# Building the subject weight table on chip (row spread on the tensor engine, residual added once) and one uniform loop with pre-credited semaphores

A Trainium2 kernel in raw Bass, reviewed for correctness before it was run.

## The reference

~~~python
import numpy as np
import jax
import jax.numpy as jnp
def _softmax(x, axis=-1):
    return jax.nn.softmax(x, axis=axis)
def _gelu(x):
    return jax.nn.gelu(x, approximate=True)
def _silu(x):
    return jax.nn.silu(x)
def _sigmoid(x):
    return jax.nn.sigmoid(x)
def _layernorm(x, axis=-1, eps=1e-05):
    m = jnp.mean(x, axis=axis, keepdims=True)
    v = jnp.var(x, axis=axis, keepdims=True)
    return (x - m) / jnp.sqrt(v + eps)
def _scatter_add(tgt, idx, src, axis=0):
    return tgt.at[idx].add(src)
def _segment_sum(src, seg, n):
    return jax.ops.segment_sum(src, seg, n)
kernel_name = 'mk_cond_resid_d1_seqx_r2_3a2dba'
def setup_inputs(seed: int=0):
    np.random.seed(seed)
    _w = jnp.asarray
    def _rec_inputs():
        import jax
        import jax.numpy as jnp
        _rk = jax.random.key(seed)
        x = -7.109e-05 + 0.9999 * jax.random.normal(jax.random.fold_in(_rk, 1), (128, 128, 1024), jnp.float32)
        _lenS = 128 - jax.random.randint(jax.random.fold_in(_rk, 7), (128,), 0, max(1, 128 // 4) + 1, jnp.int32)
        _lenS2 = 128 - jax.random.randint(jax.random.fold_in(_rk, 8), (128,), 0, max(1, 128 // 4) + 1, jnp.int32)
        itok_B_0_7 = jax.random.randint(jax.random.fold_in(_rk, 11), (128,), 0, 8, jnp.int32)
        return (x, itok_B_0_7)
    x, itok_B_0_7 = _rec_inputs()
    def _L0_cond_setup():
        import jax, jax.numpy as jnp
        import numpy as np
        B, C, D, T, N_SUBJECTS = (128, 128, 128, 1024, 8)
        key = jax.random.key(seed)
        kx, ks, kw = jax.random.split(key, 3)
        x = jax.random.normal(kx, (B, C, T), dtype=jnp.float32)
        subjects = jax.random.randint(ks, (B,), 0, N_SUBJECTS, dtype=jnp.int64)
        weights = jax.random.normal(kw, (N_SUBJECTS, C, D), dtype=jnp.float32) * (1.0 / C ** 0.5)
        return {'x': x, 'subjects': subjects, 'weights': weights}
    _L0_cond_all = _L0_cond_setup()
    _L0_cond_in = {k: v for k, v in _L0_cond_all.items() if k in ('weights',)}
    del _L0_cond_all
    return {'x': x, 'itok_B_0_7': itok_B_0_7, 'L0_cond_weights': _L0_cond_in['weights']}
def reference(x, itok_B_0_7, L0_cond_weights):
    import jax
    import jax.numpy as jnp
    def _L0_cond_ref(x, subjects, weights):
        import jax, jax.numpy as jnp
        import numpy as np
        B, C, D, T, N_SUBJECTS = (128, 128, 128, 1024, 8)
        w = weights[subjects]
        out = jnp.einsum('bct,bcd->bdt', x, w)
        return out
    x = x + _L0_cond_ref(x, itok_B_0_7, L0_cond_weights)
    return x
_drawn_inputs = setup_inputs
def setup_inputs(seed=0):
    import zlib
    import numpy as np
    out = dict(_drawn_inputs(seed))
    spreads = {}
    factors = {}
    for name, (base, spread) in spreads.items():
        noise = np.random.default_rng([zlib.crc32(name.encode()), seed]).standard_normal(out[name].shape)
        drawn = base * np.exp(spread * noise) if base else spread * noise
        out[name] = jnp.asarray(drawn.astype(out[name].dtype))
    for name, factor in factors.items():
        out[name] = (out[name] * factor).astype(out[name].dtype)
    return out
~~~

## The kernel before

This version passed the check below.

~~~python
from contextlib import ExitStack
import concourse.bass as bass
from concourse import mybir
ALU = mybir.AluOpType
F32 = mybir.dt.float32
I32 = mybir.dt.int32
TILES_PER_TURN = 8
PSUM_BUFS = 2
SELECT_BUFS = 4
BANK = 512
DMA = 16
HALF = 64
def subject_mix_kernel(nc: bass.Bass, x: bass.AP, subjects: bass.AP, weights: bass.AP, out: bass.AP):
    samples, channels, times = x.shape
    n_subjects, _, mixed = weights.shape
    row = 2 * times
    tiles = samples // 2
    turns = tiles // TILES_PER_TURN
    banks = times // BANK
    wide = 2 * mixed
    assert channels == mixed == 2 * HALF and banks * BANK == times
    assert turns * TILES_PER_TURN == tiles and TILES_PER_TURN % SELECT_BUFS == 0
    x_rows = x.rearrange("b (q e) t -> (b q) (e t)", e=2)
    out_rows = out.rearrange("b (q e) t -> (b q) (e t)", e=2)
    w_rows = weights.rearrange("n (q e) d -> q n (e d)", e=2)
    with ExitStack() as ctx:
        def sem(name):
            return ctx.enter_context(nc.semaphore(name))
        x_ring = ctx.enter_context(nc.sbuf_tensor("x_ring", [channels, TILES_PER_TURN, row], F32))
        out_ring = ctx.enter_context(nc.sbuf_tensor("out_ring", [channels, TILES_PER_TURN, row], F32))
        table = ctx.enter_context(nc.sbuf_tensor("table", [channels, n_subjects, wide], F32))
        ones = ctx.enter_context(nc.sbuf_tensor("ones", [channels, wide], F32))
        unit = ctx.enter_context(nc.sbuf_tensor("unit", [channels, wide], F32))
        selected = ctx.enter_context(nc.sbuf_tensor("selected", [channels, SELECT_BUFS, wide], F32))
        subject_row = ctx.enter_context(nc.sbuf_tensor("subject_row", [1, samples], I32))
        products = ctx.enter_context(nc.psum_tensor("products", [mixed, PSUM_BUFS, 2, times], F32))
        subjects_loaded = sem("subjects_loaded")
        table_loaded = sem("table_loaded")
        ones_ready = sem("ones_ready")
        unit_ready = sem("unit_ready")
        weights_selected = sem("weights_selected")
        x_loaded = [sem(f"x_loaded{s}") for s in range(TILES_PER_TURN)]
        stored = [sem(f"stored{s}") for s in range(TILES_PER_TURN)]
        product_ready = sem("product_ready")
        even_drained = sem("even_drained")
        odd_drained = sem("odd_drained")
        block = ctx.enter_context(nc.Block())
        @block.sync
        def _(sp):
            for g in range(2):
                sp.dma_start(table[g * HALF:(g + 1) * HALF], w_rows).then_inc(table_loaded, DMA)
            for s in range(TILES_PER_TURN):
                sp.dma_start(x_ring[:, s], x_rows[s * channels:(s + 1) * channels, :]).then_inc(x_loaded[s], DMA)
            def go_round(turn, last=False):
                for s in range(TILES_PER_TURN):
                    tile = turn * TILES_PER_TURN + s
                    sp.wait_ge(even_drained, 2 * tile + 2)
                    sp.wait_ge(odd_drained, 2 * tile + 2)
                    sp.dma_start(out_rows[bass.ds(tile * channels, channels), :],
                                 out_ring[:, s]).then_inc(stored[s], DMA)
                    if not last:
                        sp.dma_start(x_ring[:, s], x_rows[bass.ds((tile + TILES_PER_TURN) * channels, channels), :]
                                     ).then_inc(x_loaded[s], DMA)
            with sp.Fori(0, turns - 1) as turn:
                go_round(turn)
            go_round(turns - 1, last=True)
            for s in range(TILES_PER_TURN):
                sp.wait_ge(stored[s], turns * DMA)
        @block.gpsimd
        def _(pool):
            nc.gpsimd.memset(ones[:], 1.0).then_inc(ones_ready, 1)
            pool.wait_ge(ones_ready, 1)
            for g in range(2):
                part = slice(g * HALF, (g + 1) * HALF)
                nc.gpsimd.affine_select(unit[part, :], ones[part, :], [[128, 2], [-128, 2], [-1, HALF]],
                                        ALU.is_equal, 0.0, base=0, channel_multiplier=1).then_inc(unit_ready, 1)
            pool.wait_ge(unit_ready, 2)
            pool.wait_ge(subjects_loaded, DMA)
            pool.wait_ge(table_loaded, 2 * DMA)
            def go_round(turn, first=False):
                for s in range(TILES_PER_TURN):
                    k = s % SELECT_BUFS
                    tile = turn * TILES_PER_TURN + s
                    for g in range(2):
                        part = slice(g * HALF, (g + 1) * HALF)
                        subject = pool.value_load(subject_row[0:1, bass.ds(2 * tile + g, 1)],
                                                  min_val=0, max_val=n_subjects - 1)
                        if g == 0 and (not first or s >= SELECT_BUFS):
                            pool.wait_ge(product_ready, tile - SELECT_BUFS + 1)
                        picked = table[part, bass.ds(subject, 1), :].rearrange(
                            "p n (e m b) -> p (n e) b m", e=2, b=2)
                        nc.gpsimd.tensor_tensor(
                            selected[part, k, :].rearrange("p (e b m) -> p e b m", e=2, b=2), picked,
                            unit[part, :].rearrange("p (e b m) -> p e b m", e=2, b=2),
                            ALU.add).then_inc(weights_selected, 1)
            go_round(0, first=True)
            with pool.Fori(1, turns) as turn:
                go_round(turn)
        @block.tensor
        def _(pe):
            def go_round(turn, first=False):
                for s in range(TILES_PER_TURN):
                    tile = turn * TILES_PER_TURN + s
                    k, b = s % SELECT_BUFS, s % PSUM_BUFS
                    pe.wait_ge(x_loaded[s], turn * DMA + DMA)
                    pe.wait_ge(weights_selected, 2 * tile + 2)
                    if not first or s >= PSUM_BUFS:
                        pe.wait_ge(even_drained, 2 * (tile - PSUM_BUFS) + 2)
                        pe.wait_ge(odd_drained, 2 * (tile - PSUM_BUFS) + 2)
                    for n in range(banks):
                        for e in range(2):
                            for g in range(2):
                                part = slice(g * HALF, (g + 1) * HALF)
                                last = nc.tensor.matmul(
                                    products[:, b, g, n * BANK:(n + 1) * BANK],
                                    selected[part, k, e * mixed:(e + 1) * mixed],
                                    x_ring[part, s, e * times + n * BANK:e * times + (n + 1) * BANK],
                                    start=(e == 0), stop=(e == 1))
                    last.then_inc(product_ready, 1)
            go_round(0, first=True)
            with pe.Fori(1, turns) as turn:
                go_round(turn)
        @block.vector
        def _(dve):
            def go_round(turn, first=False):
                for s in range(TILES_PER_TURN):
                    tile = turn * TILES_PER_TURN + s
                    dve.wait_ge(product_ready, tile + 1)
                    if not first:
                        dve.wait_ge(stored[s], turn * DMA)
                    for b in range(2):
                        nc.vector.tensor_copy(out_ring[0:HALF, s, b * times:(b + 1) * times],
                                              products[b * HALF:(b + 1) * HALF, s % PSUM_BUFS, 0, :]
                                              ).then_inc(even_drained, 1)
            go_round(0, first=True)
            with dve.Fori(1, turns) as turn:
                go_round(turn)
        @block.scalar
        def _(act):
            act.dma_start(subject_row[:], subjects.rearrange("(a b) -> a b", a=1)).then_inc(subjects_loaded, DMA)
            def go_round(turn, first=False):
                for s in range(TILES_PER_TURN):
                    tile = turn * TILES_PER_TURN + s
                    act.wait_ge(product_ready, tile + 1)
                    if not first:
                        act.wait_ge(stored[s], turn * DMA)
                    for b in range(2):
                        nc.scalar.copy(out_ring[HALF:channels, s, b * times:(b + 1) * times],
                                       products[b * HALF:(b + 1) * HALF, s % PSUM_BUFS, 1, :]
                                       ).then_inc(odd_drained, 1)
            go_round(0, first=True)
            with act.Fori(1, turns) as turn:
                go_round(turn)
def kernel(x, itok_B_0_7, L0_cond_weights):
    import numpy as np
    import concourse.bacc as bacc
    from concourse.bass_utils import run_bass_kernel_spmd
    nc = bacc.Bacc("TRN2", target_bir_lowering=False, num_devices=1)
    inputs = {"x": np.ascontiguousarray(x), "subjects": np.ascontiguousarray(itok_B_0_7),
              "weights": np.ascontiguousarray(L0_cond_weights)}
    handles = [nc.dram_tensor(name, a.shape, mybir.dt.from_np(a.dtype), kind="ExternalInput").ap()
               for name, a in inputs.items()]
    out = nc.dram_tensor("out", inputs["x"].shape, F32, kind="ExternalOutput").ap()
    subject_mix_kernel(nc, *handles, out)
    result = run_bass_kernel_spmd(nc, [inputs], core_ids=[0])
    return result.results[0]["out"]
~~~

## The change

The weight table is now built once. One DMA loads the weights by channel, a 0/1 `spread` matmul places channel `2q+e` on partition `q` of both halves, and one vector add per `e` adds the identity for the residual while it reorders the columns. The per-sample selection then becomes a plain `tensor_copy` of a contiguous table row on GpSimd. Credits given up front with `sem_inc` (`DRAINED_FREE`, `PRODUCT_FREE`) make the first turn look like every other turn, so GpSimd and the tensor engine need only a single `Fori(0, turns)`.

~~~diff
--- before.py
+++ after.py
@@ -9,36 +9,43 @@
 SELECT_BUFS = 4
 BANK = 512
 DMA = 16
 HALF = 64
+DRAINED_FREE = 2 * PSUM_BUFS
+PRODUCT_FREE = SELECT_BUFS
 def subject_mix_kernel(nc: bass.Bass, x: bass.AP, subjects: bass.AP, weights: bass.AP, out: bass.AP):
     samples, channels, times = x.shape
     n_subjects, _, mixed = weights.shape
     row = 2 * times
     tiles = samples // 2
     turns = tiles // TILES_PER_TURN
     banks = times // BANK
     wide = 2 * mixed
-    assert channels == mixed == 2 * HALF and banks * BANK == times
+    flat = n_subjects * mixed
+    assert channels == mixed == 2 * HALF and banks * BANK == times and flat == times
     assert turns * TILES_PER_TURN == tiles and TILES_PER_TURN % SELECT_BUFS == 0
     x_rows = x.rearrange("b (q e) t -> (b q) (e t)", e=2)
     out_rows = out.rearrange("b (q e) t -> (b q) (e t)", e=2)
-    w_rows = weights.rearrange("n (q e) d -> q n (e d)", e=2)
     with ExitStack() as ctx:
         def sem(name):
             return ctx.enter_context(nc.semaphore(name))
         x_ring = ctx.enter_context(nc.sbuf_tensor("x_ring", [channels, TILES_PER_TURN, row], F32))
         out_ring = ctx.enter_context(nc.sbuf_tensor("out_ring", [channels, TILES_PER_TURN, row], F32))
+        loaded = ctx.enter_context(nc.sbuf_tensor("loaded", [channels, n_subjects, mixed], F32))
         table = ctx.enter_context(nc.sbuf_tensor("table", [channels, n_subjects, wide], F32))
         ones = ctx.enter_context(nc.sbuf_tensor("ones", [channels, wide], F32))
+        spread = ctx.enter_context(nc.sbuf_tensor("spread", [channels, wide], F32))
         unit = ctx.enter_context(nc.sbuf_tensor("unit", [channels, wide], F32))
         selected = ctx.enter_context(nc.sbuf_tensor("selected", [channels, SELECT_BUFS, wide], F32))
         subject_row = ctx.enter_context(nc.sbuf_tensor("subject_row", [1, samples], I32))
         products = ctx.enter_context(nc.psum_tensor("products", [mixed, PSUM_BUFS, 2, times], F32))
         subjects_loaded = sem("subjects_loaded")
-        table_loaded = sem("table_loaded")
+        weights_loaded = sem("weights_loaded")
         ones_ready = sem("ones_ready")
+        spread_ready = sem("spread_ready")
         unit_ready = sem("unit_ready")
+        weights_spread = sem("weights_spread")
+        table_ready = sem("table_ready")
         weights_selected = sem("weights_selected")
         x_loaded = [sem(f"x_loaded{s}") for s in range(TILES_PER_TURN)]
         stored = [sem(f"stored{s}") for s in range(TILES_PER_TURN)]
         product_ready = sem("product_ready")
@@ -46,17 +53,16 @@
         odd_drained = sem("odd_drained")
         block = ctx.enter_context(nc.Block())
         @block.sync
         def _(sp):
-            for g in range(2):
-                sp.dma_start(table[g * HALF:(g + 1) * HALF], w_rows).then_inc(table_loaded, DMA)
+            sp.dma_start(loaded[:], weights.rearrange("n c d -> c n d")).then_inc(weights_loaded, DMA)
             for s in range(TILES_PER_TURN):
                 sp.dma_start(x_ring[:, s], x_rows[s * channels:(s + 1) * channels, :]).then_inc(x_loaded[s], DMA)
             def go_round(turn, last=False):
                 for s in range(TILES_PER_TURN):
                     tile = turn * TILES_PER_TURN + s
-                    sp.wait_ge(even_drained, 2 * tile + 2)
-                    sp.wait_ge(odd_drained, 2 * tile + 2)
+                    sp.wait_ge(even_drained, DRAINED_FREE + 2 * tile + 2)
+                    sp.wait_ge(odd_drained, DRAINED_FREE + 2 * tile + 2)
                     sp.dma_start(out_rows[bass.ds(tile * channels, channels), :],
                                  out_ring[:, s]).then_inc(stored[s], DMA)
                     if not last:
                         sp.dma_start(x_ring[:, s], x_rows[bass.ds((tile + TILES_PER_TURN) * channels, channels), :]
@@ -69,45 +75,47 @@
         @block.gpsimd
         def _(pool):
             nc.gpsimd.memset(ones[:], 1.0).then_inc(ones_ready, 1)
             pool.wait_ge(ones_ready, 1)
+            nc.gpsimd.affine_select(spread[:], ones[:], [[-1, 2], [0, 2], [-2, HALF]],
+                                    ALU.is_equal, 0.0, base=0, channel_multiplier=1).then_inc(spread_ready, 1)
             for g in range(2):
                 part = slice(g * HALF, (g + 1) * HALF)
-                nc.gpsimd.affine_select(unit[part, :], ones[part, :], [[128, 2], [-128, 2], [-1, HALF]],
-                                        ALU.is_equal, 0.0, base=0, channel_multiplier=1).then_inc(unit_ready, 1)
-            pool.wait_ge(unit_ready, 2)
+                nc.gpsimd.affine_select(unit[part, :], ones[part, :], [[1, 2], [-1, mixed]],
+                                        ALU.is_equal, 0.0, base=0, channel_multiplier=2).then_inc(unit_ready, 1)
             pool.wait_ge(subjects_loaded, DMA)
-            pool.wait_ge(table_loaded, 2 * DMA)
-            def go_round(turn, first=False):
+            pool.wait_ge(table_ready, 2)
+            with pool.Fori(0, turns) as turn:
                 for s in range(TILES_PER_TURN):
                     k = s % SELECT_BUFS
                     tile = turn * TILES_PER_TURN + s
                     for g in range(2):
                         part = slice(g * HALF, (g + 1) * HALF)
                         subject = pool.value_load(subject_row[0:1, bass.ds(2 * tile + g, 1)],
                                                   min_val=0, max_val=n_subjects - 1)
-                        if g == 0 and (not first or s >= SELECT_BUFS):
-                            pool.wait_ge(product_ready, tile - SELECT_BUFS + 1)
-                        picked = table[part, bass.ds(subject, 1), :].rearrange(
-                            "p n (e m b) -> p (n e) b m", e=2, b=2)
-                        nc.gpsimd.tensor_tensor(
-                            selected[part, k, :].rearrange("p (e b m) -> p e b m", e=2, b=2), picked,
-                            unit[part, :].rearrange("p (e b m) -> p e b m", e=2, b=2),
-                            ALU.add).then_inc(weights_selected, 1)
-            go_round(0, first=True)
-            with pool.Fori(1, turns) as turn:
-                go_round(turn)
+                        if g == 0:
+                            pool.wait_ge(product_ready, PRODUCT_FREE + tile - SELECT_BUFS + 1)
+                        nc.gpsimd.tensor_copy(selected[part, k:k + 1, :],
+                                              table[part, bass.ds(subject, 1), :]).then_inc(weights_selected, 1)
         @block.tensor
         def _(pe):
-            def go_round(turn, first=False):
+            pe.sem_inc(product_ready, PRODUCT_FREE)
+            pe.wait_ge(spread_ready, 1)
+            pe.wait_ge(weights_loaded, DMA)
+            for e in range(2):
+                for n in range(banks):
+                    cols = slice(n * BANK, (n + 1) * BANK)
+                    last = nc.tensor.matmul(products[:, 0, e, cols], spread[:, e * channels:(e + 1) * channels],
+                                            loaded[:].rearrange("c n d -> c (n d)")[:, cols], start=True, stop=True)
+                last.then_inc(weights_spread, 1)
+            with pe.Fori(0, turns) as turn:
                 for s in range(TILES_PER_TURN):
                     tile = turn * TILES_PER_TURN + s
                     k, b = s % SELECT_BUFS, s % PSUM_BUFS
                     pe.wait_ge(x_loaded[s], turn * DMA + DMA)
                     pe.wait_ge(weights_selected, 2 * tile + 2)
-                    if not first or s >= PSUM_BUFS:
-                        pe.wait_ge(even_drained, 2 * (tile - PSUM_BUFS) + 2)
-                        pe.wait_ge(odd_drained, 2 * (tile - PSUM_BUFS) + 2)
+                    pe.wait_ge(even_drained, DRAINED_FREE + 2 * (tile - PSUM_BUFS) + 2)
+                    pe.wait_ge(odd_drained, DRAINED_FREE + 2 * (tile - PSUM_BUFS) + 2)
                     for n in range(banks):
                         for e in range(2):
                             for g in range(2):
                                 part = slice(g * HALF, (g + 1) * HALF)
@@ -116,17 +124,24 @@
                                     selected[part, k, e * mixed:(e + 1) * mixed],
                                     x_ring[part, s, e * times + n * BANK:e * times + (n + 1) * BANK],
                                     start=(e == 0), stop=(e == 1))
                     last.then_inc(product_ready, 1)
-            go_round(0, first=True)
-            with pe.Fori(1, turns) as turn:
-                go_round(turn)
         @block.vector
         def _(dve):
+            dve.sem_inc(even_drained, DRAINED_FREE)
+            dve.wait_ge(unit_ready, 2)
+            for e in range(2):
+                dve.wait_ge(weights_spread, e + 1)
+                nc.vector.tensor_tensor(
+                    table[:, :, e * mixed:(e + 1) * mixed].rearrange("p n (b m) -> p n m b", b=2),
+                    products[:, 0, e, :].rearrange("p (n m b) -> p n m b", n=n_subjects, b=2),
+                    unit[:, e * mixed:(e + 1) * mixed].rearrange("p (m b) -> p m b", b=2).unsqueeze(1).to_broadcast(
+                        [channels, n_subjects, HALF, 2]),
+                    ALU.add).then_inc(table_ready, 1)
             def go_round(turn, first=False):
                 for s in range(TILES_PER_TURN):
                     tile = turn * TILES_PER_TURN + s
-                    dve.wait_ge(product_ready, tile + 1)
+                    dve.wait_ge(product_ready, PRODUCT_FREE + tile + 1)
                     if not first:
                         dve.wait_ge(stored[s], turn * DMA)
                     for b in range(2):
                         nc.vector.tensor_copy(out_ring[0:HALF, s, b * times:(b + 1) * times],
@@ -137,12 +152,13 @@
                 go_round(turn)
         @block.scalar
         def _(act):
             act.dma_start(subject_row[:], subjects.rearrange("(a b) -> a b", a=1)).then_inc(subjects_loaded, DMA)
+            act.sem_inc(odd_drained, DRAINED_FREE)
             def go_round(turn, first=False):
                 for s in range(TILES_PER_TURN):
                     tile = turn * TILES_PER_TURN + s
-                    act.wait_ge(product_ready, tile + 1)
+                    act.wait_ge(product_ready, PRODUCT_FREE + tile + 1)
                     if not first:
                         act.wait_ge(stored[s], turn * DMA)
                     for b in range(2):
                         nc.scalar.copy(out_ring[HALF:channels, s, b * times:(b + 1) * times],
~~~

## The check

The check is the build for the chip, then a run in the instruction-level simulator with its race detector on. The run must end, and the outputs must be finite and agree with the reference within bounds. The ways it can end:

A. it passes
B. a data race: two accesses to the same memory (SBUF, PSUM or DRAM) that nothing orders, a PSUM bank conflict among them
C. a semaphore race: a wait that different increments can meet, or an increment or clear that is not ordered with a wait and can change what the wait sees
D. deadlock or hang: instructions wait on each other for ever, whether the build finds the cycle, the simulator stops, or the run times out
E. NaN or inf turns up in an output or on the way
F. wrong values: finite, but they differ from the reference by more than the check allows
G. a read of memory that was never written or still holds another tile's data, or an access out of bounds
H. the build refuses the kernel: no space, an operand or instruction that the hardware rules do not allow, or a check of the builder such as low-precision accumulation
I. the chip stops the program with an error

## The review, before the run

**PSUM reuse between setup and loop (highest risk).** The spread matmuls write `products[:, 0, e, cols]`, which is banks 0-1 for e=0 and banks 2-3 for e=1. Tile 0 writes the same banks.
- Between the two phases, PE waits `weights_selected >= 2`. Those increments come from Pool copies issued after `pool.wait_ge(table_ready, 2)`, and `table_ready` reaches 2 only when both vector adds have finished reading. The chain is closed.
- During setup DVE reads banks 0-1 after `weights_spread >= 1` while PE writes banks 2-3, so no bank is shared.
- `last.then_inc` sits on the second matmul of each e. Matmuls complete in order, so it covers both banks.

**Credits.**
- `product_ready` starts at 4. Pool waits for `4 + tile - 4 + 1 = tile + 1`. Tiles 0-3 pass on the credit. Tile 4 needs 5, which is tile 0's product, the last reader of slot k=0.
- `even_drained` and `odd_drained` start at 4. PE waits for `2*tile + 2`: tile 0 needs 2, tile 1 needs 4, and tile 2 needs 6, which is both drains of tile 0.
- SP waits for `4 + 2*tile + 2` and DVE/ACT wait for `4 + tile + 1`. All waits on the credited semaphores were shifted.
- Each credit is given by the engine that makes all later increments of that semaphore, ahead of them in program order. No foreign increment can meet a wait.

**Deadlock.** PE setup needs Pool (`spread_ready`) and SP (`weights_loaded`). DVE needs Pool (`unit_ready`) and PE. Pool needs DVE and ACT's subject DMA. Pool has issued everything PE and DVE need before it waits for `table_ready`, so there is no cycle.

**Other buffers.**
- `loaded` is one DMA, waited for at 16.
- `ones` is waited for before the selects. `unit` is waited for at 2 by its only reader, DVE, so Pool's dropped `unit_ready` wait is harmless.
- The two table writes cover disjoint column halves of each subject, on one engine.
- `x_ring`, `out_ring` and `stored` keep their previous protocol.

**Indices.**
- `spread` is 1 where `p - e - 2m == 0`, for both copies of m. Output partition `dup*64+m` therefore holds channel `2m+e`.
- `unit` is 1 where `2p + e - d == 0`. The previous select passed on partitions 64-127, which shows that p counts from the slice start.
- The add reads `d = 2m+b` and writes column `b*64+m`, the order the drains expect.
- The product sums both e halves, giving x plus the mixed term.

**Shapes and limits.**
- The vector add has three free dims per operand. That fits the 3-D tensor_tensor patterns named in the Trainium skill, "DVE: scalar operands, raw-bit mode, write accounting and state across instructions".
- It has one PSUM and one SBUF input, which meets the one-PSUM-input rule in the Trainium skill, "PSUM — Partial Sum Buffer".
- Reading 1024 fp32 across two banks is what the drains already did.
- Each matmul writes 512 columns, one bank. `flat == times` holds at 1024.
- SBUF use is about 148 KiB per partition. `products` still takes exactly 16 KiB.

**Numerics and initialisation.** The spread multiplies by 0 and 1 in fp32. `loaded`, `spread`, `unit` and `table` are fully written before they are read.

**Least trust.** `DRAINED_FREE + 2 * (tile - PSUM_BUFS) + 2` now runs at turn 0, where `tile - 2` is -2 before the rest brings it to 2. A builder that refuses a negative intermediate would stop here, though signed or wrapping arithmetic gives the right value. The second place is `sem_inc` with a step of 4, if the builder or the race detector dislikes a sequencer increment on a semaphore that engine instructions also raise. Both look benign.

Chances: A 86%, B 2%, C 3%, D 2%, E 1%, F 1%, G 1%, H 3%, I 1%.

Forecast: A.

## The result

The version failed with a data race.

~~~text
RaceCondition: Serialization hazard (Pool instruction with Q7 core 4 reading SBUF partitions 64-79 then Pool instruction with Q7 core 0 reading SBUF partitions 64-79): the earlier instruction is Pool instruction #7 and engine Pool is only synchronized with Pool instructions through #5 when the current instruction issues; two Q7 cores both reading, or both writing, the same 16 SBUF partitions at the same time can corrupt data and hang the Pool engine (seen on trn2 hardware). Make the Pool engine wait for the earlier instruction's completion before it issues the current one.
Earlier instruction:
I-296 :  PL TensorScalarAffineSelect wait:S[ones_ready]>=1 out=[dt.float32@spread_set:[[256, 128], [1, 256]]] in=[R[Pool_zero], dt.float32@ones_set:[[256, 128], [1, 256]]] base=0 pattern=[[-1, 2], [0, 2], [-2, 64]] channel_multiplier=1 compare_op=AluOpType.is_equal fill_value=nan  update:S[spread_ready]++1
Current instruction:
I-298 :  PL TensorScalarAffineSelect out=[dt.float32@unit_set+16384:[[256, 64], [1, 256]]] in=[R[Pool_zero], dt.float32@ones_set+16384:[[256, 64], [1, 256]]] base=0 pattern=[[1, 2], [-1, 128]] channel_multiplier=2 compare_op=AluOpType.is_equal fill_value=nan  update:S[unit_ready]++1
~~~

## The repair

A later version passed the same check. Against the failing version:

~~~diff
--- before.py
+++ after.py
@@ -78,8 +78,11 @@
             pool.wait_ge(ones_ready, 1)
             nc.gpsimd.affine_select(spread[:], ones[:], [[-1, 2], [0, 2], [-2, HALF]],
                                     ALU.is_equal, 0.0, base=0, channel_multiplier=1).then_inc(spread_ready, 1)
+            pool.wait_ge(spread_ready, 1)
             for g in range(2):
                 part = slice(g * HALF, (g + 1) * HALF)
+                if g:
+                    pool.wait_ge(unit_ready, g)
                 nc.gpsimd.affine_select(unit[part, :], ones[part, :], [[1, 2], [-1, mixed]],
                                         ALU.is_equal, 0.0, base=0, channel_multiplier=2).then_inc(unit_ready, 1)
             pool.wait_ge(subjects_loaded, DMA)
~~~

## Why

The race lies in the GpSimd setup, between two `affine_select` instructions with no wait between them. Their outputs are different tensors, so no data passes from one to the other. They collide on the SBUF partitions that they read, and on which Q7 core reads them.

The first is new and covers all 128 partitions: `nc.gpsimd.affine_select(spread[:], ones[:], ...)`. It is I-296 in the message. With 16 partitions per core, core 4 serves partitions 64-79, core 5 serves 80-95, core 6 serves 96-111 and core 7 serves 112-127.

Next comes the loop `for g in range(2)`. At g=1 `part` is 64:128, and the instruction is `nc.gpsimd.affine_select(unit[part, :], ones[part, :], ...)`. It is I-298: its address `ones_set+16384` is 16384 / 256 = 64 rows in. The message puts core 0 on partitions 64-79 there, so cores are counted from the start of the slice. Cores 1 to 3 then take 80-95, 96-111 and 112-127.

Every block in the upper half therefore changes hands: 4 to 0, 5 to 1, 6 to 2, 7 to 3. The message names the first pair. Core 0 may finish partitions 0-15 of I-296, do its share of the g=0 select, and start on 64-79 while core 4 still reads them for I-296.

The only Pool wait before these instructions is `pool.wait_ge(ones_ready, 1)`, which covers the memset. The tool says the same: Pool is synchronized only through #5, and I-296 is #7. `spread_ready` is waited for by the tensor engine alone, which does not hold Pool back.

The select at g=0 does not have this fault. It starts at partition 0, so cores 0 to 3 serve the same blocks as in I-296.

The earlier kernel kept clear of this. Its only full-width Pool instruction was the memset, followed by `pool.wait_ge(ones_ready, 1)`. Every later Pool compute instruction covered one half, so after that wait each block of 16 kept the same core.

In the repair, `pool.wait_ge(spread_ready, 1)` before the loop removes the fault. `spread_ready` rises when I-296 completes, so I-298 can issue only afterwards. This is the wait that the message asks for and a real ordering, so it cures the fault. It also separates the two instructions' writes to partitions 64-127, which change cores in the same way.

The lines `if g:` and `pool.wait_ge(unit_ready, g)` order the g=1 select after the g=0 select. Those two use the same cores on disjoint partitions, and the earlier kernel passed with no wait between its two half-width selects. On that evidence the lines are not needed, though a version with only the first wait was not run.

The half-width copies in the loop were already ordered after I-296: `spread_ready` to the tensor engine, `weights_spread` to the vector engine, `table_ready` to Pool. The repair changes nothing else, so the credits, the PSUM reuse and the vector adds passed as written.

The message is a statement about missing order. It does not show whether the two reads would have overlapped in time.

## On a chip

Yes, it can: the tool message says that two Q7 cores reading the same 16 partitions at once can corrupt data and hang the Pool engine, "seen on trn2 hardware". The Trainium skill, "GPSIMD Engine Reference", says that consecutive Pool instructions are no barrier between Q7 cores, so nothing in the kernel holds core 0 back until core 4 is done. Whether this pair would overlap in a given run on a chip was not run.

## The review in hindsight

The review gave B 2% and forecast a pass. The step that stopped short is "`ones` is waited for before the selects." It checked that the reads of `ones` come after the memset and then closed the buffer. It did not ask whether several readers of one buffer on one engine need order between them.

The deadlock paragraph's "Pool has issued everything PE and DVE need" is right about issue order, but it says nothing of the order between the Q7 cores. Which core serves which partitions was never worked out.

The code shows the ranges and the missing wait; that two cores' reads can clash is stated by the message. `spread[:], ones[:]` covers partitions 0-127, `unit[part, :], ones[part, :]` at g=1 covers 64-127, and no `pool.wait_ge` stands between them. The review even noted that "p counts from the slice start" on partitions 64-127. Asking the same question of the cores could have put core 0 on partitions that core 4 serves in the full-width select.

Its remark on the dropped `unit_ready` wait stands: that wait came after both selects and could not have ordered them. The checks of credits, PSUM reuse and indices also stand, since the repaired version left those lines alone and passed. The two places named as least trusted were not the fault.

## What to carry to other kernels

When a GpSimd instruction is added or its partition range changes, write down which Q7 core serves each block of 16 partitions, counting from the start of each slice that it reads or writes. If a block changes core between two Pool instructions that both read or both write it, or of which one writes bytes there that the other reads, Pool must wait for the first to complete, even where the tensors differ or are only read. A full-width instruction followed by one that starts at partition 64 can be such a pair; two half-width instructions on different halves share no block. A wait by another engine on the first instruction's semaphore does not by itself hold Pool back.
